# Attention output projection of the second phase: weight layout, its loads and clear, and the accumulating matmuls into the spare PSUM bank

A Trainium2 kernel in raw Bass, reviewed for correctness before it was run.

## The reference

~~~python
import numpy as np
import jax
import jax.numpy as jnp
def _softmax(x, axis=-1):
    return jax.nn.softmax(x, axis=axis)
def _gelu(x):
    return jax.nn.gelu(x, approximate=True)
def _silu(x):
    return jax.nn.silu(x)
def _sigmoid(x):
    return jax.nn.sigmoid(x)
def _layernorm(x, axis=-1, eps=1e-05):
    m = jnp.mean(x, axis=axis, keepdims=True)
    v = jnp.var(x, axis=axis, keepdims=True)
    return (x - m) / jnp.sqrt(v + eps)
def _scatter_add(tgt, idx, src, axis=0):
    return tgt.at[idx].add(src)
def _segment_sum(src, seg, n):
    return jax.ops.segment_sum(src, seg, n)
kernel_name = 'mk_sandwich_d1_jaxref_r8_bacea6'
def setup_inputs(seed: int=0):
    np.random.seed(seed)
    _w = jnp.asarray
    def _L0_attn_setup():
        import jax, jax.numpy as jnp
        import numpy as np
        B, S, D_MODEL = (2, 256, 128)
        NUM_HEADS, ATTN_DIM = (16, 64)
        key = jax.random.key(seed)
        ks = jax.random.split(key, 9)
        scale = 1.0 / np.sqrt(D_MODEL)
        states = jax.random.normal(ks[0], (B, S, D_MODEL), dtype=jnp.float32)
        Wq = jax.random.normal(ks[1], (D_MODEL, NUM_HEADS * ATTN_DIM), dtype=jnp.float32) * scale
        bq = jnp.zeros((NUM_HEADS * ATTN_DIM,), dtype=jnp.float32)
        Wk = jax.random.normal(ks[2], (D_MODEL, NUM_HEADS * ATTN_DIM), dtype=jnp.float32) * scale
        bk = jnp.zeros((NUM_HEADS * ATTN_DIM,), dtype=jnp.float32)
        Wv = jax.random.normal(ks[3], (D_MODEL, NUM_HEADS * ATTN_DIM), dtype=jnp.float32) * scale
        bv = jnp.zeros((NUM_HEADS * ATTN_DIM,), dtype=jnp.float32)
        Wo = jax.random.normal(ks[4], (NUM_HEADS * ATTN_DIM, D_MODEL), dtype=jnp.float32) * scale
        bo = jnp.zeros((D_MODEL,), dtype=jnp.float32)
        return {'states': states, 'Wq': Wq, 'bq': bq, 'Wk': Wk, 'bk': bk, 'Wv': Wv, 'bv': bv, 'Wo': Wo, 'bo': bo}
    _L0_attn_in = _L0_attn_setup()
    def _L0_ffn_setup():
        import jax, jax.numpy as jnp
        import numpy as np
        import math
        D = 128
        H = 16
        E = 8
        TOPK = 2
        LAT = D // 2
        KPH = LAT // H
        HD = D // H
        def _forward(hs, q_w, q_b, k_w, k_b, v_w, v_b, o_w, o_b, router_w, router_b, w1, b1, w2, b2):
            B, S, _ = hs.shape
            Q = (hs @ q_w + q_b).reshape(B, S, H, HD).transpose(0, 2, 1, 3)
            K = (hs @ k_w + k_b).reshape(B, S, H, KPH).transpose(0, 2, 1, 3)
            V = (hs @ v_w + v_b).reshape(B, S, H, KPH).transpose(0, 2, 1, 3)
            scores = jnp.einsum('bhsk,bhtk->bhst', Q[..., :KPH], K) / math.sqrt(KPH)
            attn = jax.nn.softmax(scores, axis=-1)
            ao = jnp.einsum('bhst,bhtv->bhsv', attn, V)
            ao = ao.transpose(0, 2, 1, 3).reshape(B, S, H * KPH)
            ao = jnp.concatenate([ao, jnp.zeros((B, S, D - LAT), ao.dtype)], axis=-1)
            mla_out = ao @ o_w + o_b
            probs = jax.nn.softmax(mla_out @ router_w + router_b, axis=-1)
            topw, topi = jax.lax.top_k(probs, TOPK)
            topw = topw / (topw.sum(-1, keepdims=True) + 1e-08)
            combine = jnp.sum(jax.nn.one_hot(topi, E, dtype=probs.dtype) * topw[..., None], axis=-2)
            h1 = jnp.einsum('bsd,edf->ebsf', mla_out, w1) + b1[:, None, None, :]
            h1 = jax.nn.gelu(h1, approximate=False)
            h2 = jnp.einsum('ebsf,efd->ebsd', h1, w2) + b2[:, None, None, :]
            moe_out = jnp.einsum('bse,ebsd->bsd', combine, h2)
            return hs + 0.3 * moe_out
        key = jax.random.key(seed)
        ks = jax.random.split(key, 16)
        s = 0.02
        inp = {'hidden_states': jax.random.normal(ks[0], (2, 256, D), jnp.float32), 'q_w': jax.random.normal(ks[1], (D, D), jnp.float32) * s, 'q_b': jnp.zeros((D,), jnp.float32), 'k_w': jax.random.normal(ks[2], (D, LAT), jnp.float32) * s, 'k_b': jnp.zeros((LAT,), jnp.float32), 'v_w': jax.random.normal(ks[3], (D, LAT), jnp.float32) * s, 'v_b': jnp.zeros((LAT,), jnp.float32), 'o_w': jax.random.normal(ks[4], (D, D), jnp.float32) * s, 'o_b': jnp.zeros((D,), jnp.float32), 'router_w': jax.random.normal(ks[5], (D, E), jnp.float32) * s, 'router_b': jnp.zeros((E,), jnp.float32), 'w1': jax.random.normal(ks[6], (E, D, 2 * D), jnp.float32) * s, 'b1': jnp.zeros((E, 2 * D), jnp.float32), 'w2': jax.random.normal(ks[7], (E, 2 * D, D), jnp.float32) * s, 'b2': jnp.zeros((E, D), jnp.float32)}
        return inp
    _L0_ffn_in = _L0_ffn_setup()
    _d = {'L0_attn_states': _L0_attn_in['states'], 'L0_attn_Wq': _L0_attn_in['Wq'], 'L0_attn_bq': _L0_attn_in['bq'], 'L0_attn_Wk': _L0_attn_in['Wk'], 'L0_attn_bk': _L0_attn_in['bk'], 'L0_attn_Wv': _L0_attn_in['Wv'], 'L0_attn_bv': _L0_attn_in['bv'], 'L0_attn_Wo': _L0_attn_in['Wo'], 'L0_attn_bo': _L0_attn_in['bo'], 'L0_ffn_q_w': _L0_ffn_in['q_w'], 'L0_ffn_q_b': _L0_ffn_in['q_b'], 'L0_ffn_k_w': _L0_ffn_in['k_w'], 'L0_ffn_k_b': _L0_ffn_in['k_b'], 'L0_ffn_v_w': _L0_ffn_in['v_w'], 'L0_ffn_v_b': _L0_ffn_in['v_b'], 'L0_ffn_o_w': _L0_ffn_in['o_w'], 'L0_ffn_o_b': _L0_ffn_in['o_b'], 'L0_ffn_router_w': _L0_ffn_in['router_w'], 'L0_ffn_router_b': _L0_ffn_in['router_b'], 'L0_ffn_w1': _L0_ffn_in['w1'], 'L0_ffn_b1': _L0_ffn_in['b1'], 'L0_ffn_w2': _L0_ffn_in['w2'], 'L0_ffn_b2': _L0_ffn_in['b2']}
    _x0 = _d['L0_attn_states']
    _d['L0_attn_states'] = jax.random.normal(jax.random.fold_in(jax.random.key(seed), 1), (4, 1024, 128), dtype=_x0.dtype)
    del _x0
    return _d
def reference(L0_attn_states, L0_attn_Wq, L0_attn_bq, L0_attn_Wk, L0_attn_bk, L0_attn_Wv, L0_attn_bv, L0_attn_Wo, L0_attn_bo, L0_ffn_q_w, L0_ffn_q_b, L0_ffn_k_w, L0_ffn_k_b, L0_ffn_v_w, L0_ffn_v_b, L0_ffn_o_w, L0_ffn_o_b, L0_ffn_router_w, L0_ffn_router_b, L0_ffn_w1, L0_ffn_b1, L0_ffn_w2, L0_ffn_b2):
    def _L0_attn_ref(states, Wq, bq, Wk, bk, Wv, bv, Wo, bo):
        import jax, jax.numpy as jnp
        import numpy as np
        B, S, D_MODEL = (2, 256, 128)
        NUM_HEADS, ATTN_DIM = (16, 64)
        b, s, _ = states.shape
        h, d = (NUM_HEADS, ATTN_DIM)
        def proj(W, bias):
            y = jnp.tanh(states @ W + bias)
            return y.reshape(b, s, h, d).transpose(0, 2, 1, 3)
        q, k, v = (proj(Wq, bq), proj(Wk, bk), proj(Wv, bv))
        alpha = jnp.einsum('bhqd,bhkd->bhqk', q, k) / jnp.sqrt(jnp.float32(d))
        causal = jnp.tril(jnp.ones((s, s), dtype=bool))
        alpha = jnp.where(causal, alpha, jnp.finfo(jnp.float32).min)
        alpha = jax.nn.softmax(alpha, axis=-1)
        ctx = jnp.einsum('bhqk,bhkd->bhqd', alpha, v)
        ctx = ctx.transpose(0, 2, 1, 3).reshape(b, s, h * d)
        return jnp.tanh(ctx @ Wo + bo)
    def _L0_ffn_ref(hidden_states, q_w, q_b, k_w, k_b, v_w, v_b, o_w, o_b, router_w, router_b, w1, b1, w2, b2):
        import jax, jax.numpy as jnp
        import numpy as np
        import math
        D = 128
        H = 16
        E = 8
        TOPK = 2
        LAT = D // 2
        KPH = LAT // H
        HD = D // H
        def _forward(hs, q_w, q_b, k_w, k_b, v_w, v_b, o_w, o_b, router_w, router_b, w1, b1, w2, b2):
            B, S, _ = hs.shape
            Q = (hs @ q_w + q_b).reshape(B, S, H, HD).transpose(0, 2, 1, 3)
            K = (hs @ k_w + k_b).reshape(B, S, H, KPH).transpose(0, 2, 1, 3)
            V = (hs @ v_w + v_b).reshape(B, S, H, KPH).transpose(0, 2, 1, 3)
            scores = jnp.einsum('bhsk,bhtk->bhst', Q[..., :KPH], K) / math.sqrt(KPH)
            attn = jax.nn.softmax(scores, axis=-1)
            ao = jnp.einsum('bhst,bhtv->bhsv', attn, V)
            ao = ao.transpose(0, 2, 1, 3).reshape(B, S, H * KPH)
            ao = jnp.concatenate([ao, jnp.zeros((B, S, D - LAT), ao.dtype)], axis=-1)
            mla_out = ao @ o_w + o_b
            probs = jax.nn.softmax(mla_out @ router_w + router_b, axis=-1)
            topw, topi = jax.lax.top_k(probs, TOPK)
            topw = topw / (topw.sum(-1, keepdims=True) + 1e-08)
            combine = jnp.sum(jax.nn.one_hot(topi, E, dtype=probs.dtype) * topw[..., None], axis=-2)
            h1 = jnp.einsum('bsd,edf->ebsf', mla_out, w1) + b1[:, None, None, :]
            h1 = jax.nn.gelu(h1, approximate=False)
            h2 = jnp.einsum('ebsf,efd->ebsd', h1, w2) + b2[:, None, None, :]
            moe_out = jnp.einsum('bse,ebsd->bsd', combine, h2)
            return hs + 0.3 * moe_out
        return _forward(hidden_states, q_w, q_b, k_w, k_b, v_w, v_b, o_w, o_b, router_w, router_b, w1, b1, w2, b2)
    x = L0_attn_states
    x = x + _layernorm(_L0_attn_ref(_layernorm(x, axis=-1), L0_attn_Wq, L0_attn_bq, L0_attn_Wk, L0_attn_bk, L0_attn_Wv, L0_attn_bv, L0_attn_Wo, L0_attn_bo), axis=-1)
    x = x + _layernorm(_L0_ffn_ref(_layernorm(x, axis=-1), L0_ffn_q_w, L0_ffn_q_b, L0_ffn_k_w, L0_ffn_k_b, L0_ffn_v_w, L0_ffn_v_b, L0_ffn_o_w, L0_ffn_o_b, L0_ffn_router_w, L0_ffn_router_b, L0_ffn_w1, L0_ffn_b1, L0_ffn_w2, L0_ffn_b2), axis=-1)
    return x
_drawn_inputs = setup_inputs
def setup_inputs(seed=0):
    import zlib
    import numpy as np
    out = dict(_drawn_inputs(seed))
    spreads = {'L0_attn_bq': (0.0, 0.364),
     'L0_attn_bk': (0.0, 0.8),
     'L0_attn_bv': (0.0, 0.1),
     'L0_attn_bo': (0.0, 0.1),
     'L0_ffn_q_b': (0.0, 0.8),
     'L0_ffn_k_b': (0.0, 0.8),
     'L0_ffn_v_b': (0.0, 0.8),
     'L0_ffn_o_b': (0.0, 0.8),
     'L0_ffn_router_b': (0.0, 0.8),
     'L0_ffn_b1': (0.0, 0.8),
     'L0_ffn_b2': (0.0, 0.8)}
    factors = {'L0_ffn_q_w': 8.0,
     'L0_ffn_k_w': 8.0,
     'L0_ffn_v_w': 8.0,
     'L0_ffn_o_w': 8.0,
     'L0_ffn_router_w': 8.0,
     'L0_ffn_w1': 8.0,
     'L0_ffn_w2': 8.0}
    for name, (base, spread) in spreads.items():
        noise = np.random.default_rng([zlib.crc32(name.encode()), seed]).standard_normal(out[name].shape)
        drawn = base * np.exp(spread * noise) if base else spread * noise
        out[name] = jnp.asarray(drawn.astype(out[name].dtype))
    for name, factor in factors.items():
        out[name] = (out[name] * factor).astype(out[name].dtype)
    return out
~~~

## The kernel before

This version failed with a data race:

~~~text
PsumBankConflict: PSUM bank conflict (core 0): PE WRITE(psum) and the earlier PE WRITE(psum) both use PSUM bank 7, partitions 0-31, and nothing orders them: the earlier instruction is PE instruction #6671 and engine PE is only synchronized with PE instructions through #6656. PSUM collision: two Tensor Engine matmuls from different row tiles (stationary operands at SBUF partitions 0 and 32, tiling mode 32x128) write the same PSUM bank quadrant (partitions 0-127 and 0-127) without ordering. The PE array runs different row tiles of one tiling mode concurrently; on trn2 this is NRT error 1004 (PSUM_COLLISION) at 4 or more fp32 columns per matmul and silently wrong sums at 1-2 columns. Order the two with a semaphore wait, or put them on different banks. (neuron-cc's scheduler fences such pairs, in a pass concourse does not run; Tile serializes the accesses to each PSUM bank.)
Prior Instruction I-7000 :  PE Matmult wait:S[ow_in]>=128 out=[dt.float32@psum_set+3584:[[4096, 128], [1, 128]]] in=[dt.float32@arena_set+7168:[[38400, 32], [1, 128]], dt.float32@arena_set+8208:[[38400, 32], [1, 128]]] start_tensor_calc=True stop_tensor_calc=False tile_size=(32, 128) tile_position=(0, 0) 
Current Instruction I-7001 :  PE Matmult out=[dt.float32@psum_set+3840:[[4096, 128], [1, 128]]] in=[dt.float32@arena_set+1235968:[[38400, 32], [1, 128]], dt.float32@arena_set+1237008:[[38400, 32], [1, 128]]] start_tensor_calc=True stop_tensor_calc=False tile_size=(32, 128) tile_position=(32, 0) 
~~~

Parts that the change does not touch are left out, as marked.

~~~python
from contextlib import ExitStack
import concourse.bass as bass
from concourse import mybir
F32 = mybir.dt.float32
F16 = mybir.dt.float16
BF16 = mybir.dt.bfloat16
U32 = mybir.dt.uint32
ALU = mybir.AluOpType
ACT = mybir.ActivationFunctionType
AX = mybir.AxisListType
P = 128
B, S, D = 4, 1024, 128
T = S // P
NT = B * T
HALF = 512
H1, DH = 16, 64
PAIRS = H1 // 2
N1 = B * PAIRS
WSCALE = 64.0
H2, KD = 16, 4
LAT = H2 * KD
GH = 4
GROUPS = H2 // GH
N2 = B * GROUPS
PARTS = 3
ROWS = 32
TOPROWS = PARTS
PRODUCTS = 6
E, F = 8, 256
FC = F // P
EPS = 1e-5
LOWEST = -3.4e38
CAUSAL = [
# ... lines 34 to 39 left out
WIDTH = [1024, 1024, 1024, 1024, 512]
QSLOT, KSLOT, VSLOT, OSLOT, NSLOT = 0, 2, 4, 7, 9
# ... lines 42 to 56 left out
def build(nc, states, Wq, bq, Wk, bk, Wv, bv, Wo, bo, q_w, q_b, k_w, k_b, v_w, v_b, o_w, o_b,
# ... lines 58 to 60 left out
    q_dram, k_dram, kpm_dram = (nc.dram_tensor(f"latent_{name}", (B, GROUPS, ROWS, GH, S), BF16, kind="Internal").ap()
                                for name in ("q", "k", "kpm"))
    with ExitStack() as ctx:
        def sb(name, shape, dt=F32):
            return ctx.enter_context(nc.sbuf_tensor(name, shape, dt))
        def sem(name):
            return ctx.enter_context(nc.semaphore(name))
# ... lines 68 to 72 left out
        psum = ctx.enter_context(nc.psum_tensor("psum", [P, 8 * HALF], F32))
        def bank(n, count=1):
            return psum[:, n * HALF:(n + count) * HALF]
        X = sb("X", [P, NT, D])
# ... lines 77 to 97 left out
        ARENA, TOP = 38400, 3 * E * F
# ... lines 99 to 110 left out
        ROW_FILLS = 6
# ... lines 112 to 128 left out
        SMALL = 4 + 5 + 2 * KD
# ... lines 130 to 140 left out
        with nc.Block() as block:
            @block.sync
            def _(sp):
# ... lines 144 to 146 left out
                HD = D // H2
# ... lines 148 to 151 left out
                for at, src, step in ((0, q_b, HD), (LAT, k_b, KD)):
                    rows = src.rearrange("(a g j r) -> a g r j", a=1, g=GROUPS, r=step)
                    for g in range(GROUPS):
                        now = slice(at + g * GH * KD, at + (g + 1) * GH * KD)
                        sp.dma_start(b_lat_in[:, now].rearrange("a (d j) -> a d j", d=KD), rows[:, g, 0:KD, :],
                                     allow_slow_non_contiguous=True).then_inc(small_in, 16)
            @block.scalar
            def _(act):
# ... lines 160 to 189 left out
                for t in range(2):
                    half = slice(t * LAT, (t + 1) * LAT)
                    nc.scalar.copy(w_lat[:, half].rearrange("p (g d j) -> p g d j", g=GROUPS, d=KD),
                                   w_lat_in[:, half].rearrange("p (g j d) -> p g d j", g=GROUPS, d=KD)).then_inc(a0s, 1)
                nc.scalar.activation(acc[:, :, :], bo_b[:, :].unsqueeze(1).to_broadcast([P, NT, D]), ACT.Copy, scale=WSCALE
                                     ).then_inc(a0s, 1)
                act.wait_ge(a0s, 6)
            @block.gpsimd
            def _(pool):
# ... lines 199 to 205 left out
                nc.gpsimd.memset(ones, 1.0).then_inc(consts, 1)
                nc.gpsimd.memset(zero_rows[0:ROWS, :], 0.0).then_inc(rows_filled, 1)
                nc.gpsimd.memset(minus_rows[0:ROWS, :], -1.0).then_inc(rows_filled, 1)
                pool.wait_ge(consts, 1)
                nc.gpsimd.tensor_copy(identb[:, :], ident[:, :]).then_inc(consts, 1)
# ... lines 211 to 230 left out
            def _(dve):
# ... lines 232 to 255 left out
                rows = vb_hi.rearrange("p (n c) -> p n c", n=PAIRS)
                nc.vector.tensor_copy(W_all[0:32, :, VSLOT + 2, :], rows[0:32]).then_inc(wlo_done, 1)
                nc.vector.scalar_tensor_tensor(
                    W_all[32:64, :, VSLOT + 2, :], vbias[32:64, :].rearrange("p (n c) -> p n c", n=PAIRS), WSCALE,
                    rows[32:64], ALU.mult, ALU.subtract).then_inc(wlo_done, 1)
                for b in range(B):
                    dve.wait_ge(xt_hi, b + 1)
# ... lines 263 to 305 left out
        SC = bank(0, 4).rearrange("p (s c) -> p s c", s=2)
        PJ = bank(4, 2)
        OUT = bank(6, 2)
# ... lines 309 to 320 left out
        PAIR_DMAS = 3
        SUM_LO, SUM_HI = 4, 7
        NORM_FROM = PAIRS + 2
        NORMED = N1 - NORM_FROM
        PEELED = 4
# ... lines 326 to 366 left out
        with nc.Block() as block:
# ... lines 368 to 394 left out
            def _(pe):
# ... lines 396 to 406 left out
                def values(n, par):
# ... lines 408 to 414 left out
                    for t in range(T):
# ... lines 416 to 419 left out
                        nc.tensor.matmul(o, xT[par][:, 1, tok], w_v[par][:, 0, :], start=False, stop=False)
                        last = nc.tensor.matmul(o, pick_bias, w_v[par][:, 2, :], start=False, stop=True)
                    last.then_inc(vproj_done, 1)
                def scores(n, g, par):
# ... lines 424 to 430 left out
                    for kt, q0, w, c in CAUSAL[g]:
                        for m, (k, q) in enumerate(passes):
                            for s in range(2):
                                rows = slice(s * DH, (s + 1) * DH)
                                last = nc.tensor.matmul(SC[:, s, c:c + w], k[rows, kt * P:(kt + 1) * P], q[rows, q0:q0 + w],
                                                        start=(m == 0), stop=(m == 2), skip_group_check=True)
                    last.then_inc(scores_done, 1)
                def context(n, g, par):
# ... lines 439 to 446 left out
                    for kt, q0, w, c in CAUSAL[g]:
                        first = (g, kt) in ((0, 0), (1, 0))
                        for s in range(2):
                            last = nc.tensor.matmul(
                                OUT[s * DH:(s + 1) * DH, q0:q0 + w], vals[par][:, kt, s * DH:(s + 1) * DH],
                                probs[g][:, s, c:c + w], start=first, stop=(g == 4), skip_group_check=True)
                    last.then_inc(pv_done, 1)
                def denominators(n, par):
# ... lines 455 to 458 left out
                    for half in range(2):
                        now = slice(half * HALF, (half + 1) * HALF)
                        for s in range(2):
                            last = nc.tensor.matmul(PJ[s * DH:(s + 1) * DH, now], ones, sums[par][:, s, now],
                                                    start=True, stop=True, skip_group_check=True)
                        last.then_inc(den_done, 1)
                def output(n, par):
# ... lines 466 to 511 left out
            def _(act):
# ... lines 513 to 568 left out
                for dram, first in ((q_dram, zero_rows), (k_dram, minus_rows), (kpm_dram, zero_rows)):
                    for rows, src in ((slice(0, TOPROWS), first), (slice(TOPROWS + PRODUCTS * KD, ROWS), zero_rows)):
                        count = (rows.stop - rows.start) * GH
                        act.dma_start(dram[:, :, rows, :, :].rearrange("b g r j t -> (r j) (b g) t"),
                                      src[0:count, :].unsqueeze(1).to_broadcast([count, N2, S])).then_inc(rows_set, 16)
                value_tanh(0, 0)
# ... lines 575 to 720 left out
                        scale_ctx(i - 1, 1 - par)
                low_part(0, 0, 0)
                low_part(0, 1, 0)
                each_pair(dve, pair)
                ahead = Steps(dve, d2)
                last_sums(N1 - 1, 1)
                low_ctx(N1 - 2, 0)
                read_denominators(N1 - 1)
                invert(N1 - 1)
                spread(N1 - 1)
                scale_ctx(N1 - 1, 1)
                dve.wait_ge(tile_added, 2 * T)
                input_moments(ahead, 0)
                low_ctx(N1 - 1, 1)
                add_output(N1 - 2)
                input_moments(ahead, 1)
                add_output(N1 - 1)
                inputs(dve, 0)
                inputs(dve, 1)
        top = Arena(ARENA - TOP, ARENA)
        experts_in = top.take(E * F).rearrange("p (e f) -> p e f", e=E)
        w1_parts, w2_parts = (top.take(E * F, F16).rearrange("p (e h f) -> p e h f", e=E, h=2) for _ in range(2))
        experts_got, w_split = sem("experts_got"), sem("w_split")
        a2 = Arena()
        lat_vals = a2.take(NT * LAT).rearrange("p (t c) -> p t c", t=NT)
        q_rows, k_rows, kpm_rows = ([a2.take(S // 2, BF16) for _ in range(2)] for _ in range(3))
        v_cols = [a2.take(T * GH * ROWS).rearrange("p (t j c) -> p t j c", t=T, j=GH) for _ in range(2)]
        ow_rows = a2.take(GROUPS * D).rearrange("p (g d) -> p g d", g=GROUPS)
        out_norm, outT = a2.take(HALF // 2), a2.take(HALF // 2)
        out_rden = a2.take(2 * HALF // 2 // ROWS)
        aoT = a2.take(GROUPS * HALF).rearrange("p (g h c) -> p g h c", g=GROUPS, h=2)
        half_tops = a2.take(2 * T * GH).rearrange("p (k t j) -> p k t j", k=2, t=T)
        tops = a2.take(T * GH).rearrange("p (t j) -> p t j", t=T)
        top_rest = a2.take(T * GH).rearrange("p (t j) -> p t j", t=T)
        top_parts = a2.take(T * P // 2, BF16).rearrange("p (t j r) -> p t j r", t=T, j=GH)
        gap = a2.take(S).rearrange("p (i c) -> p i c", i=2)
        e_probs = [a2.take(S) for _ in range(4)]
        hsT, hs_now = a2.take(S), a2.take(S)
        qk, qk_rest, kpm, kpm_rest = (a2.take(S) for _ in range(4))
        qk_part = [a2.take(S // 2, BF16) for _ in range(PARTS)]
        kpm_part = [a2.take(S // 2, BF16) for _ in range(PARTS)]
        LEFT = NT - NORMED
        left_mv = a2.take(LEFT * 2).rearrange("p (t c) -> p t c", t=LEFT)
        left_rstd = a2.take(LEFT)
        left_tanh, left_stats, left_pow, left_normed, left_added = (
            sem("left_tanh"), sem("left_stats"), sem("left_pow"), sem("left_normed"), sem("left_added"))
        hsT_ps, hsT_ready, qk_ps, lv_ps = sem("hsT_ps"), sem("hsT_ready"), sem("qk_ps"), sem("lv_ps")
        qk_ready, rest_ready, lv_ready = sem("qk_ready"), sem("rest_ready"), sem("lv_ready")
        part_ready = [sem(f"part_ready{c}") for c in range(PARTS)]
        kpm_ready, kpm_rest_ready = sem("kpm_ready"), sem("kpm_rest_ready")
        kpm_part_ready = [sem(f"kpm_part_ready{c}") for c in range(PARTS)]
        parts_out, states_in = sem("parts_out"), sem("states_in")
        STORES = 3 * PARTS
        cols_clear, cols_set, tops_clear, ow_clear, norm_clear, acc_set = (
            sem("cols_clear"), sem("cols_set"), sem("tops_clear"), sem("ow_clear"), sem("norm_clear"), sem("acc_set"))
        ow_in = sem("ow_in")
        qk_in = [sem(f"qk_in{m}") for m in range(2)]
        kpm_in = [sem(f"kpm_in{m}") for m in range(2)]
# ... lines 779 to 786 left out
        SLOT = [bank(0, 2), bank(2, 2), bank(4, 2)]
        OT, SPARE = bank(6), bank(7)
        ITEMS = 32
        LEAD = 24
        ABS = (2, 5, 8, 11, 14)
        TOPS_PER, GAPS_PER = ITEMS - len(ABS), len(ABS)
        SHIFT_AT = 13
        TOPS1_AT, TOPS0_AT = 11, 27
        TURN1_AT, INVERT1_AT, SCALED1_AT, TURN0_AT, SCALED0_AT = 2, 4, 12, 18, 24
        HELD = {TURN1_AT: (), TURN1_AT + 1: (0, 1), TURN0_AT: (), TURN0_AT + 1: (16, 17)}
        PROJECT_AT, LAST_PROJECT_AT = (14, 20), 26
        HS_AT, QK_AT, LV_AT = (0, 3), (6, 9), 14
# ... lines 799 to 839 left out
        KROWS = slice(0, P)
        with nc.Block() as block:
            @block.sync
            def _(sp):
                RUNS_Q = ((0, 1, 3), (3, 2, 2), (4, 1, 1))
                RUNS_K = ((2, 1, 3), (0, 5, 2), (1, 1, 1))
                def store(b, g, c, dram, run, rows, part):
                    first, step, count = run
                    at = slice(first, first + step * (count - 1) + 1, step)
                    v = dram[b, g:g + 1, TOPROWS:TOPROWS + PRODUCTS * KD, :, :] if isinstance(b, int) else \
                        dram[bass.ds(b, 1), g, TOPROWS:TOPROWS + PRODUCTS * KD, :, :]
                    v = v.rearrange("o (p d) j t -> (o d j) p t", d=KD)[:, at, :]
                    sp.dma_start(v, part[rows + g * KD * GH:rows + (g + 1) * KD * GH, :].unsqueeze(1).to_broadcast(
                        [KD * GH, count, S])).then_inc(parts_out, 16)
                def store_part(b, g, c):
                    wait_apart(sp, part_ready[c], b + 1)
                    store(b, g, c, q_dram, RUNS_Q[c], 0, qk_part[c])
                    store(b, g, c, k_dram, RUNS_K[c], LAT, qk_part[c])
                def store_kpm(b, g, c):
                    wait_apart(sp, kpm_part_ready[c], b + 1)
                    store(b, g, c, kpm_dram, RUNS_K[c], LAT, kpm_part[c])
                def load(b, gi):
                    par = gi % 2
                    for dst, src, got in ((q_rows, q_dram, qk_in), (k_rows, k_dram, qk_in), (kpm_rows, kpm_dram, kpm_in)):
                        for j in range(GH):
                            v = src[b, gi:gi + 1, :, j, :] if isinstance(b, int) else src[bass.ds(b, 1), gi, :, j, :]
                            sp.dma_start(dst[par][ROWS * j:ROWS * (j + 1), :], v.rearrange("o r t -> (o r) t")
                                         ).then_inc(got[par], 16)
                def load_ow():
                    sp.wait_ge(ow_clear, 1)
                    rows = o_w[0:LAT, :].rearrange("(g j d) n -> j d g n", g=GROUPS, j=GH)
                    for j in range(GH):
                        for quarter in range(2):
                            at = ROWS * (2 * (j % 2) + quarter) + KD * (j // 2)
                            sp.dma_start(ow_rows[at:at + KD, :, :], rows[j, :, :, :]).then_inc(ow_in, 16)
                def group(b, gi, last=False):
                    n = number(b, gi)
                    if not last:
                        if at_least(n, 1):
                            wait_apart(sp, sc_done, ITEMS * n)
                        if gi == GROUPS - 1:
                            wait_apart(sp, parts_out, 16 * STORES * GROUPS * (b + 2))
                        load(*after(b, gi))
                    if is_first(n):
                        for g in range(2, GROUPS):
                            for c in range(PARTS):
                                store_part(0, g, c)
                                store_kpm(0, g, c)
                        load_ow()
                        sp.dma_start(experts_in, w1.rearrange("e d f -> d e f")).then_inc(experts_got, 16)
                        sp.wait_ge(parts_out, 16 * STORES * GROUPS)
                    if prepares(b) and gi == 0:
                        wait_apart(sp, hs_ready, b + 2)
                        if at_least(b, 1):
                            wait_apart(sp, hsT_ps, 2 * b + 2)
                        sp.dma_start(hs_now.rearrange("p (t d) -> p t d", t=T), batch_tiles(hs, b + 1, 0, T)
                                     ).then_inc(states_in, 16)
                    if prepares(b) and gi in (1, 2):
                        for c in ((0,), (1, 2))[gi - 1]:
                            for g in range(GROUPS):
                                store_part(b + 1, g, c)
                            for g in range(GROUPS):
# ... lines 902 to 918 left out
            def _(pe):
                def turn_states(src, h, dst):
                    for t in range(GH):
                        last = nc.tensor.transpose(dst[:, t * P:(t + 1) * P], src[:, GH * h + t, :], ident[:, :])
                    last.then_inc(hsT_ps, 1)
                def queries_keys(h, dst):
                    nc.tensor.matmul(dst, w_lat[:, :], hsT[:, h * HALF:(h + 1) * HALF], start=True, stop=True
                                     ).then_inc(qk_ps, 1)
                def latent_values():
                    for t in range(T):
                        last = nc.tensor.matmul(SPARE[:, t * LAT:(t + 1) * LAT], hsT[:, t * P:(t + 1) * P],
                                                w_lv[:, :], start=True, stop=True, skip_group_check=True)
                    last.then_inc(lv_ps, 1)
                def scores(par, u, dst):
                    h, kt, pr = u // 16, u % 16 // 2, u % 2
                    for i in range(2):
                        rows = slice(ROWS * (2 * pr + i), ROWS * (2 * pr + i + 1))
                        last = nc.tensor.matmul(dst[:, i * HALF:(i + 1) * HALF], k_rows[par][rows, kt * P:(kt + 1) * P],
                                                q_rows[par][rows, h * HALF:(h + 1) * HALF], start=True, stop=True)
                    last.then_inc(sc_done, 1)
                def values(n, par, u):
# ... lines 940 to 945 left out
                    for i in range(2):
                        for quarter in range(2):
                            c, at = 2 * i + quarter, i * HALF + quarter * HALF // 2
                            last = nc.tensor.matmul(
                                OT[ROWS * c:ROWS * (c + 1), h * HALF // 2:(h + 1) * HALF // 2],
                                v_cols[par][:, kt, 2 * pr + i, :], e_probs[u % 4][:, at:at + HALF // 2],
                                start=(kt == 0 and pr == 0), stop=(kt == T - 1 and pr == 1), skip_group_check=True)
                    last.then_inc(ov_done, 1)
                def maxima(n, par, m, dst):
                    qt, pr, kh = m // 4, m // 2 % 2, m % 2
                    k, at = (kpm_rows[par], 1 - kh) if is_abs(n, m) else (k_rows[par], kh)
                    for i in range(2):
                        rows = slice(ROWS * (2 * pr + i), ROWS * (2 * pr + i + 1))
                        last = nc.tensor.matmul(dst[:, i * HALF:(i + 1) * HALF], q_rows[par][rows, qt * P:(qt + 1) * P],
                                                k[rows, at * HALF:(at + 1) * HALF], start=True, stop=True)
                    last.then_inc(mx_done, 1)
                def rows_here(n, m, par, pair):
                    if m == 0:
                        pe.wait_ge(qk_in[par], 16 * 2 * GH * pair)
                    if m == (0 if is_first(n) else 2 * ABS[0]):
                        pe.wait_ge(kpm_in[par], 16 * GH * pair)
                def turn_tops(n, h):
                    pe.wait_ge(parts_ready, 2 * n + h + 1)
                    for t in range(GH):
                        last = nc.tensor.transpose(SPARE.bitcast(BF16)[:, t * P:(t + 1) * P],
                                                   top_parts[:, GH * h + t, :, :].rearrange("p j r -> p (j r)"), identb[:, :])
                    last.then_inc(topT_done, 1)
                def project(b, h, step):
                    if step == 0:
                        pe.wait_ge(ao_ready, 2 * (GROUPS * b + GROUPS - 1) + h + 1)
                        pe.wait_ge(ow_in, 16 * 2 * GH)
                    parity = step // 2
                    for g in (0, 1) if step % 2 == 0 else (2, 3):
                        for t in (0, 2, 1, 3):
                            at = ROWS * (2 * parity + t // 2)
                            last = nc.tensor.matmul(SPARE[:, t * P:(t + 1) * P],
                                                    aoT[at:at + ROWS, g, h, t % 2 * P:(t % 2 + 1) * P],
                                                    ow_rows[at:at + ROWS, g, :], start=(g == 0 and parity == 0),
                                                    stop=(g == GROUPS - 1 and parity == 1), skip_group_check=True)
                    if step == 3:
                        last.then_inc(proj_done, 1)
                def spare(b, gi, u, last):
                    n = number(b, gi)
                    prep = gi == 1 and prepares(b)
                    add = gi == 0 and at_least(b, 1)
                    if prep and u in HS_AT:
                        h = HS_AT.index(u)
                        if h == 0:
                            pe.wait_ge(states_in, 16 * (b + 1))
                        else:
                            pe.wait_ge(hsT_ready, 2 * b + 3)
                        turn_states(hs_now.rearrange("p (t d) -> p t d", t=T), h, SPARE)
                    if prep and u in QK_AT:
                        h = QK_AT.index(u)
                        if h == 0:
                            pe.wait_ge(hsT_ready, 2 * b + 4)
                        else:
                            pe.wait_ge(qk_ready, 2 * b + 3)
                        queries_keys(h, SPARE)
                    if u == TOPS1_AT:
                        if prep:
                            pe.wait_ge(qk_ready, 2 * b + 4)
                        turn_tops(n, 1)
                    if prep and u == LV_AT:
                        pe.wait_ge(tops_ready, 2 * n + 2)
                        latent_values()
# ... lines 1012 to 1079 left out
                pe.wait_ge(proj_added, 2 * B - 1)
                for step in range(4):
                    project(B - 1, 1, step)
            @block.scalar
            def _(act):
# ... lines 1085 to 1089 left out
                def queries_keys(b, h):
                    act.wait_ge(qk_ps, 2 * b + h + 1)
                    if h == 0:
                        act.wait_ge(rest_ready, b)
                        act.wait_ge(kpm_ready, b)
                    nc.scalar.activation(qk[:, h * HALF:(h + 1) * HALF], SPARE, ACT.Identity, bias=b_lat[:, 0:1]
                                         ).then_inc(qk_ready, 1)
                def exp(n, u, src):
                    act.wait_ge(sc_done, ITEMS * n + u + 1)
                    upto(act, ov_done, ITEMS * n + u - 3)
                    nc.scalar.activation(e_probs[u % 4], src, ACT.Exp, scale=KD ** -0.5).then_inc(e_done, 1)
                def difference(n, m, src, before):
                    act.wait_ge(mx_done, ITEMS * n + m + 1)
# ... lines 1103 to 1110 left out
                def group(b, gi, last=False):
                    n = number(b, gi)
                    for u in range(ITEMS):
# ... lines 1114 to 1117 left out
                        if gi == 1 and prepares(b):
                            for h in range(2):
                                if u == HS_AT[h] + 1:
                                    states(b + 1, h, SPARE)
                                if u == QK_AT[h] + 1:
                                    queries_keys(b + 1, h)
# ... lines 1124 to 1141 left out
            def _(pool):
                def take_values(b, gi):
                    n = number(b, gi)
                    at = gi * GH * KD
                    v = batch_tiles(lat_vals, b, 0, T)
                    wait_apart(pool, lv_ready, b + 1)
                    if at_least(n, 2):
                        wait_apart(pool, ov_done, ITEMS * (n - 1))
                    for a in range(2):
                        src = v[:, :, at + 2 * KD * a:at + 2 * KD * (a + 1)].rearrange("p t (j d) -> p t j d", d=KD)
                        last = nc.gpsimd.tensor_copy(v_cols[gi % 2][:, :, 2 * a:2 * a + 2, KD * a:KD * (a + 1)], src)
                    last.then_inc(v_ready, 1)
                def split_tops(n, h):
                    now = slice(GH * h, GH * (h + 1))
                    k = 2 * n + h + 1
                    if at_least(n, 1):
# ... lines 1158 to 1167 left out
                def scale_outputs(n, h):
                    k = 2 * n + h + 1
                    wait_apart(pool, out_inverted, k)
                    if at_least_reg(k, 2):
                        wait_apart(pool, ao_ready, k - 1)
                    v = outT.rearrange("p (b r) -> p b r", r=ROWS)[:, :, 0:2 * KD].rearrange("p b (a d) -> p b a d", d=KD)
                    o = out_norm.rearrange("p (b r) -> p b r", r=ROWS)[:, :, 0:2 * KD].rearrange("p b (a d) -> p b a d", d=KD)
                    r = out_rden.rearrange("p (b a) -> p b a", a=2).unsqueeze(3).to_broadcast([P, HALF // 2 // ROWS, 2, KD])
                    nc.gpsimd.tensor_tensor(o, v, r, ALU.mult).then_inc(out_scaled, 1)
                def at_least_reg(k, n):
# ... lines 1178 to 1201 left out
                def third_parts(b):
# ... lines 1203 to 1205 left out
                    nc.gpsimd.tensor_tensor(kpm_part[2][KROWS, :], kpm_rest[KROWS, :], kpm_part[1][KROWS, :], ALU.subtract
                                            ).then_inc(kpm_part_ready[2], 1)
                def split_experts(k, step):
                    parts = (w1_parts, w2_parts)[k]
                    pool.wait_ge(experts_got, 16 * (k + 1))
                    pool.wait_ge(w_split, 3 * k + step)
                    if step == 0:
                        nc.gpsimd.tensor_scalar(experts_in, experts_in, WSCALE, None, ALU.mult).then_inc(w_split, 1)
                    elif step == 1:
                        nc.gpsimd.tensor_copy(parts[:, :, 0, :], experts_in).then_inc(w_split, 1)
                    else:
# ... lines 1217 to 1222 left out
                        take_values(*after(b, gi))
                    if at_least(n, 1):
                        scale_outputs(n - 1, 1)
                    split_tops(n, 1)
                    if prepares(b) and gi == 1:
                        key_sums(b + 1)
                        first_parts(b + 1)
                    if prepares(b) and gi == 2:
                        third_parts(b + 1)
                    if final:
                        split_experts(*((0, 0), (0, 2), (1, 0), (1, 2))[gi])
                    scale_outputs(n, 0)
                    if not last:
                        split_tops(n + 1, 0)
                    if prepares(b) and gi == 1:
                        second_parts(b + 1)
                    if final and not last and gi != 1:
                        split_experts(gi // 2, 1)
                nc.gpsimd.memset(half_tops.rearrange("p k t j -> p (k t j)"), LOWEST).then_inc(tops_clear, 1)
                nc.gpsimd.memset(top_parts.rearrange("p t j r -> p (t j r)").bitcast(F32), 0.0).then_inc(tops_clear, 1)
                pool.wait_ge(left_stats, 1)
                nc.gpsimd.tensor_scalar(left_rstd, left_mv[:, :, 1], EPS, None, ALU.add).then_inc(left_pow, 1)
                pool.wait_ge(left_pow, 1)
                nc.gpsimd.tensor_tensor(left_rstd, left_rstd, mhalf[:, 0:LEFT], ALU.pow).then_inc(left_pow, 1)
                for v in v_cols:
                    nc.gpsimd.memset(v.rearrange("p t j c -> p (t j c)"), 0.0).then_inc(cols_clear, 1)
                nc.gpsimd.memset(out_norm, 0.0).then_inc(norm_clear, 1)
                nc.gpsimd.memset(ow_rows.rearrange("p g d -> p (g d)"), 0.0).then_inc(ow_clear, 1)
                pool.wait_ge(cols_clear, 2)
                for v in v_cols:
                    for a in range(2):
                        nc.gpsimd.memset(v[:, :, 2 * a:2 * a + 2, 2 * KD + a:2 * KD + a + 1], 1.0).then_inc(cols_set, 1)
                input_deviation(pool, 2)
                input_deviation(pool, 3)
                pool.wait_ge(left_added, 1)
                nc.gpsimd.tensor_copy(acc[:, NORMED:, :], wide(ob_b[:, :], LEFT)).then_inc(acc_set, 1)
                pool.wait_ge(cols_set, 4)
                pool.wait_ge(norm_clear, 1)
                pool.wait_ge(tops_clear, 2)
                take_values(0, 0)
                split_tops(0, 0)
                each_group(pool, group)
            @block.vector
            def _(dve):
                steps = Steps(dve, d2)
                def read_item(n, m, src):
                    qt, pr, kh = m // 4, m // 2 % 2, m % 2
                    if m % 16 == 0 and at_least(n, 1):
                        dve.wait_ge(parts_ready, 2 * n - 1 + m // 16)
                    if not is_abs(n, m):
                        dve.wait_ge(mx_done, ITEMS * n + m + 1)
                        nc.vector.tensor_reduce(half_tops[:, kh, qt, 2 * pr:2 * pr + 2],
                                                src.rearrange("p (i c) -> p i c", i=2), AX.X, ALU.max).then_inc(top_done, 1)
                    elif kh == 1:
                        wait_apart(dve, gap_ready, gaps_by(n, m))
# ... lines 1278 to 1284 left out
                    if m % 16 == 15:
                        now = slice(GH * (m // 16), GH * (m // 16 + 1))
                        dve.wait_ge(top_done, tops_by(n, m))
                        nc.vector.tensor_tensor(tops[:, now, :], half_tops[:, 0, now, :], half_tops[:, 1, now, :], ALU.max
                                                ).then_inc(top_found, 1)
                def lower_queries(n, par, h):
                    dve.wait_ge(topT_done, 2 * n + h + 1)
                    v = q_rows[par][:, h * HALF:(h + 1) * HALF]
                    nc.vector.tensor_tensor(v, SPARE.bitcast(BF16)[:, 0:HALF], v, ALU.add).then_inc(tops_ready, 1)
                def turn_outputs(n, h):
                    k = 2 * n + h + 1
# ... lines 1296 to 1299 left out
                def invert_outputs(n, h):
                    dve.wait_ge(out_turned, 2 * n + h + 1)
                    nc.vector.reciprocal(out_rden.rearrange("p (b a) -> p b a", a=2),
                                         outT.rearrange("p (b r) -> p b r", r=ROWS)[:, :, 2 * KD:2 * KD + 2]
                                         ).then_inc(out_inverted, 1)
                def turn_back(b, gi, h):
                    dve.wait_ge(out_scaled, 2 * number(b, gi) + h + 1)
                    if at_least(b, 1):
                        dve.wait_ge(proj_done, 2 * b - 1 + h)
                    nc.vector.transpose(aoT[:, gi, h, :], out_norm).then_inc(ao_ready, 1)
                def add_projected(b, h):
                    dve.wait_ge(proj_done, 2 * b + h + 1)
                    v = batch_tiles(acc, b, GH * h, GH)
                    nc.vector.tensor_tensor(v, SPARE.rearrange("p (t c) -> p t c", t=GH), v, ALU.add).then_inc(proj_added, 1)
                def latent_values(b):
                    dve.wait_ge(lv_ps, b + 1)
                    nc.vector.tensor_tensor(batch_tiles(lat_vals, b, 0, T), SPARE.rearrange("p (t c) -> p t c", t=T),
                                            wide(vb_b[:, :]), ALU.add).then_inc(lv_ready, 1)
                def group(b, gi, last=False):
# ... lines 1319 to 1386 left out
                dve.wait_ge(ao_ready, 2 * N2 - 1)
                v, o = (x.rearrange("p (b r) -> p b r", r=ROWS)[:, :, 0:2 * KD].rearrange("p b (a d) -> p b a d", d=KD)
                        for x in (outT, out_norm))
                nc.vector.tensor_tensor(o, v, out_rden.rearrange("p (b a) -> p b a", a=2).unsqueeze(3).to_broadcast(
                    [P, HALF // 2 // ROWS, 2, KD]), ALU.mult).then_inc(out_scaled, 1)
                turn_back(B - 1, GROUPS - 1, 1)
                add_projected(B - 1, 1)
        a4 = Arena()
        TC = P // E
# ... lines 1396 to 1413 left out
        HP = [bank(0, 2), bank(2, 2)]
        YP = [bank(4, 2), bank(6, 2)]
        LOGITS = [bank(n)[:, 0:T * E] for n in (4, 6, 5, 7)]
        TURNED = [*YP, *HP]
# ... lines 1418 to 1431 left out
        LOWS_SHARED = 3
        BIASES_AT = 2
        HT = T // 2
# ... lines 1435 to 1447 left out
        with nc.Block() as block:
# ... lines 1449 to 1474 left out
            def _(pe):
# ... lines 1476 to 1479 left out
                def route(b):
                    pe.wait_ge(mT_ready, b + 1)
                    pe.wait_ge(mhi_ready, b % 2 + 1)
                    for t in range(T):
                        last = nc.tensor.matmul(LOGITS[b][:, t * E:(t + 1) * E], mT_b[b][:, t * P:(t + 1) * P],
                                                w_router[:, :], start=True, stop=True, skip_group_check=True)
                    last.then_inc(lg_ps, 1)
                def hidden(e, par, b, first):
# ... lines 1488 to 1531 left out
                def bias(b):
# ... lines 1533 to 1537 left out
                    for half in range(2):
                        first = at + half * T // 2
                        last = nc.tensor.matmul(YP[(b + 1) % 2][:, half * HALF:(half + 1) * HALF], cT[:, k * P:(k + 1) * P],
                                                b2_diag[:, first:first + T // 2, :].rearrange("p t d -> p (t d)"),
                                                start=True, stop=True)
                    last.then_inc(b2_done, 1)
                def expert(e, par, biases=False):
# ... lines 1545 to 1551 left out
                for b in range(B):
                    route(b)
                hidden(0, 0, 0, True)
                hidden(0, 0, 1, False)
                output(0, 0, 0)
# ... lines 1557 to 1561 left out
                bias(0)
                expert(1, 1, biases=True)
                with pe.Fori(1, E // 2) as k:
                    for par in range(2):
# ... lines 1566 to 1635 left out
            def _(dve):
                steps = Steps(dve, d4)
                def step(ins):
                    steps.done(ins)
                    steps.now()
# ... lines 1641 to 1725 left out
_INS = ["L0_attn_states", "L0_attn_Wq", "L0_attn_bq", "L0_attn_Wk", "L0_attn_bk", "L0_attn_Wv", "L0_attn_bv",
# ... lines 1727 to 1729 left out
def kernel(**inputs):
# ... lines 1731 to 1735 left out
    for name in _INS:
        a = np.ascontiguousarray(inputs[name])
        arrays[f"in_{name}"] = a
        args.append(nc.dram_tensor(f"in_{name}", a.shape, mybir.dt.from_np(a.dtype), kind="ExternalInput").ap())
    out = nc.dram_tensor("out_x", (B, S, D), F32, kind="ExternalOutput").ap()
# ... lines 1741 to 1744 left out
~~~

## The change

The output projection is rebuilt so that every matmul contracts over all 128 partitions instead of a 32-row tile, which removes concurrent row tiles writing one PSUM bank. `ow_rows` now holds two copies of the weights, one per query quarter, each zero outside the rows of its own quarter. One full-height matmul per token tile and head group then selects the right rows of `aoT`. Each of the four steps handles one head group and accumulates into `SPARE`.

~~~diff
--- before.py
+++ after.py
@@ -744,9 +744,9 @@
         a2 = Arena()
         lat_vals = a2.take(NT * LAT).rearrange("p (t c) -> p t c", t=NT)
         q_rows, k_rows, kpm_rows = ([a2.take(S // 2, BF16) for _ in range(2)] for _ in range(3))
         v_cols = [a2.take(T * GH * ROWS).rearrange("p (t j c) -> p t j c", t=T, j=GH) for _ in range(2)]
-        ow_rows = a2.take(GROUPS * D).rearrange("p (g d) -> p g d", g=GROUPS)
+        ow_rows = a2.take(2 * GROUPS * D).rearrange("p (k g d) -> p k g d", k=2, g=GROUPS)
         out_norm, outT = a2.take(HALF // 2), a2.take(HALF // 2)
         out_rden = a2.take(2 * HALF // 2 // ROWS)
         aoT = a2.take(GROUPS * HALF).rearrange("p (g h c) -> p g h c", g=GROUPS, h=2)
         half_tops = a2.take(2 * T * GH).rearrange("p (k t j) -> p k t j", k=2, t=T)
@@ -870,9 +870,9 @@
                     rows = o_w[0:LAT, :].rearrange("(g j d) n -> j d g n", g=GROUPS, j=GH)
                     for j in range(GH):
                         for quarter in range(2):
                             at = ROWS * (2 * (j % 2) + quarter) + KD * (j // 2)
-                            sp.dma_start(ow_rows[at:at + KD, :, :], rows[j, :, :, :]).then_inc(ow_in, 16)
+                            sp.dma_start(ow_rows[at:at + KD, quarter, :, :], rows[j, :, :, :]).then_inc(ow_in, 16)
                 def group(b, gi, last=False):
                     n = number(b, gi)
                     if not last:
                         if at_least(n, 1):
@@ -973,16 +973,12 @@
                 def project(b, h, step):
                     if step == 0:
                         pe.wait_ge(ao_ready, 2 * (GROUPS * b + GROUPS - 1) + h + 1)
                         pe.wait_ge(ow_in, 16 * 2 * GH)
-                    parity = step // 2
-                    for g in (0, 1) if step % 2 == 0 else (2, 3):
-                        for t in (0, 2, 1, 3):
-                            at = ROWS * (2 * parity + t // 2)
-                            last = nc.tensor.matmul(SPARE[:, t * P:(t + 1) * P],
-                                                    aoT[at:at + ROWS, g, h, t % 2 * P:(t % 2 + 1) * P],
-                                                    ow_rows[at:at + ROWS, g, :], start=(g == 0 and parity == 0),
-                                                    stop=(g == GROUPS - 1 and parity == 1), skip_group_check=True)
+                    for t in range(GH):
+                        last = nc.tensor.matmul(SPARE[:, t * P:(t + 1) * P], aoT[:, step, h, t % 2 * P:(t % 2 + 1) * P],
+                                                ow_rows[:, t // 2, step, :], start=(step == 0),
+                                                stop=(step == GROUPS - 1), skip_group_check=True)
                     if step == 3:
                         last.then_inc(proj_done, 1)
                 def spare(b, gi, u, last):
                     n = number(b, gi)
@@ -1246,9 +1242,9 @@
                 nc.gpsimd.tensor_tensor(left_rstd, left_rstd, mhalf[:, 0:LEFT], ALU.pow).then_inc(left_pow, 1)
                 for v in v_cols:
                     nc.gpsimd.memset(v.rearrange("p t j c -> p (t j c)"), 0.0).then_inc(cols_clear, 1)
                 nc.gpsimd.memset(out_norm, 0.0).then_inc(norm_clear, 1)
-                nc.gpsimd.memset(ow_rows.rearrange("p g d -> p (g d)"), 0.0).then_inc(ow_clear, 1)
+                nc.gpsimd.memset(ow_rows.rearrange("p k g d -> p (k g d)"), 0.0).then_inc(ow_clear, 1)
                 pool.wait_ge(cols_clear, 2)
                 for v in v_cols:
                     for a in range(2):
                         nc.gpsimd.memset(v[:, :, 2 * a:2 * a + 2, 2 * KD + a:2 * KD + a + 1], 1.0).then_inc(cols_set, 1)
~~~

## The check

The check is the build for the chip, then a run in the instruction-level simulator with its race detector on. The run must end, and the outputs must be finite and agree with the reference within bounds. The ways it can end:

A. it passes
B. a data race: two accesses to the same memory (SBUF, PSUM or DRAM) that nothing orders, a PSUM bank conflict among them
C. a semaphore race: a wait that different increments can meet, or an increment or clear that is not ordered with a wait and can change what the wait sees
D. deadlock or hang: instructions wait on each other for ever, whether the build finds the cycle, the simulator stops, or the run times out
E. NaN or inf turns up in an output or on the way
F. wrong values: finite, but they differ from the reference by more than the check allows
G. a read of memory that was never written or still holds another tile's data, or an access out of bounds
H. the build refuses the kernel: no space, an operand or instruction that the hardware rules do not allow, or a check of the builder such as low-precision accumulation
I. the chip stops the program with an error

## The review, before the run

**Row tiles and PE ordering.** The old conflict came from stationary operands at partitions 0 and 32 writing bank 7. Now `aoT[:, step, h, ...]` and `ow_rows[:, t // 2, step, :]` span all partitions. The projection has one row tile, so the reported conflict is gone.

**Layout.** `values` puts head j = 2·pr + i, quarter c, at partitions 32·(2i + c) + 4·pr + d. `load_ow` writes `at = ROWS * (2 * (j % 2) + quarter) + KD * (j // 2)`, which agrees. Token tile t of a half lies in quarter t // 2, columns (t % 2)·128. Copy k = t // 2 is nonzero only in that quarter's rows, so the other quarter contributes zero. Source `rows[j]` and the destination are both [4, 4, 128].

**Uninitialised data.** The memset covers all 1024 words of `ow_rows`. `turn_back` writes all 128 partitions of `aoT` from `out_norm`, whose unused columns were cleared. No NaN meets a zero weight.

**Semaphores.** SP waits on `ow_clear` before the loads. Eight DMAs give 8·16 = 128, equal to `pe.wait_ge(ow_in, 16 * 2 * GH)`. `ao_ready` reaches 2·(4b+3)+h+1 once all four groups of a half are in place. `turn_back` waits for `proj_done` ≥ 2b−1+h, exactly the count after project(b−1, h). `proj_done` still rises once per half, at step 3.

**Space.** `ow_rows` grows from 512 to 1024 words at arena offset 7168, so `aoT` moves from 8208 to 8720. The visible `a2` takes end near 25774. The expert region starts at 38400 − 6144 = 32256. Only the omitted lines could change that.

**Accumulation in bank 7: the least trusted place.** `SPARE` is one bank holding four 128-column regions. Each region accumulates over four steps, with t inside the step:

`for t in range(GH): ... start=(step == 0), stop=(step == GROUPS - 1), skip_group_check=True`

All four matmuls of step 0 carry `start`. The PSUM page of the Trainium skill says a first matmul clears the written-bits of its whole 2 KiB bank in every quadrant it writes, not just its own columns. Each of these matmuls writes all four quadrants. Tracing the bits:

- Step 0, t=0: columns 0–127 written, bits set.
- Step 0, t=1: bank bits cleared; only columns 128–255 set.
- Step 0, t=2: cleared again; only 256–383 set.
- Step 0, t=3: cleared again; only 384–511 set.
- Step 1, t=0, 1, 2: no start and bits clear, so each overwrites its step-0 product. t=3 adds.
- Steps 2 and 3: every region adds.

Three of four token tiles therefore end with groups 1+2+3 and lose group 0, heads 0–3. This repeats for every half, hitting 24 of 32 token tiles. `add_projected` adds the short sum to `acc`, which feeds the router and the experts.

The loss is large: four of sixteen heads disappear from `mla_out`, and top-2 routing can change. All values stay finite. `skip_group_check=True` suppresses any group complaint, and the matmuls are in order on one engine, so no race report is expected.

The phase-1 `context` starts only at `(g, kt) in ((0, 0), (1, 0))`, and `values` keeps simultaneous groups in separate quadrants. Neither protection exists here. The old code had the same flags, but it stopped at the conflict between its first two projection matmuls, so it never tested these sums. Starting only at `step == 0 and t == 0` would leave the other three regions' bits clear for their first overwrite.

**Others.** Single-shot users of `SPARE`, such as `latent_values`, start and stop in one matmul and are safe.

Chances: A 9%, B 7%, C 1%, D 2%, E 1%, F 76%, G 2%, H 1%, I 1%.

Forecast: F

## The result

The version gave wrong values.

~~~text
output 0 (4, 1024, 128): relative error 1.608e-01 (under 2e-2 is asked for); farthest at (1, 312, 49): -0.9625434875488281 for 2.3159022331237793
~~~

## The repair

A later version passed the same check. Against the failing version:

~~~diff
--- before.py
+++ after.py
@@ -968,22 +968,23 @@
                     pe.wait_ge(parts_ready, 2 * n + h + 1)
                     for t in range(GH):
                         last = nc.tensor.transpose(SPARE.bitcast(BF16)[:, t * P:(t + 1) * P],
                                                    top_parts[:, GH * h + t, :, :].rearrange("p j r -> p (j r)"), identb[:, :])
                     last.then_inc(topT_done, 1)
                 def project(b, h, step):
                     if step == 0:
                         pe.wait_ge(ao_ready, 2 * (GROUPS * b + GROUPS - 1) + h + 1)
                         pe.wait_ge(ow_in, 16 * 2 * GH)
-                    for t in range(GH):
-                        last = nc.tensor.matmul(SPARE[:, t * P:(t + 1) * P], aoT[:, step, h, t % 2 * P:(t % 2 + 1) * P],
-                                                ow_rows[:, t // 2, step, :], start=(step == 0),
-                                                stop=(step == GROUPS - 1), skip_group_check=True)
+                    for g in range(GROUPS):
+                        last = nc.tensor.matmul(SPARE[:, step * P:(step + 1) * P],
+                                                aoT[:, g, h, step % 2 * P:(step % 2 + 1) * P],
+                                                ow_rows[:, step // 2, g, :], start=(g == 0), stop=(g == GROUPS - 1),
+                                                skip_group_check=True)
                     if step == 3:
                         last.then_inc(proj_done, 1)
                 def spare(b, gi, u, last):
                     n = number(b, gi)
                     prep = gi == 1 and prepares(b)
                     add = gi == 0 and at_least(b, 1)
                     if prep and u in HS_AT:
                         h = HS_AT.index(u)
                         if h == 0:
~~~

## Why

**The fault.** The lines at fault are in `project`:

`for t in range(GH):` with `start=(step == 0), stop=(step == GROUPS - 1), skip_group_check=True`

The output `SPARE[:, t * P:(t + 1) * P]` is one of four 128-column regions of a single bank, `bank(7)`. Each region is a sum over four head groups, one per `step`. All four sums are therefore open at the same time, in the same bank and on all 128 partitions, and each begins with its own `start`.

The PSUM page of the Trainium skill says that a starting matmul clears the written-bits of the whole 2 KiB bank in every quadrant it writes. The data stays. A later matmul without `start` overwrites where the bit is clear and adds where it is set.

Order of events in one call sequence for a half:

- Step 0, t=0 writes columns 0–127 and sets their bits.
- Step 0, t=1 clears the bank's bits and sets only 128–255. t=2 and t=3 do the same for their own columns.
- After step 0, only columns 384–511 still have their bits set.
- Step 1, t=0, 1 and 2 find clear bits and replace the group-0 product. t=3 adds.
- Steps 2 and 3 add everywhere.

Three token tiles of four hold groups 1+2+3 only, so heads 0–3 are missing. This repeats in each of the eight halves. `add_projected` adds the short sum to `acc`. In the reference, this projection's result feeds the router and the experts.

Every value stays finite and the matmuls run in order on one engine, so the run ends with only the comparison failing: relative error 1.608e-01 against 2e-2. The farthest element is at row 312. If tiles follow sequence order, that is token tile 2, in the first half and one of the three that lose a group. The tile mapping in `batch_tiles` is left out, so this is only consistent with the fault.

**The repair.** The repaired `project` makes `step` the token tile and loops `for g in range(GROUPS)` inside it, with `start=(g == 0), stop=(g == GROUPS - 1)`.

The set of sixteen matmuls per half is the same as before: same operands, same output region, same flag for each (tile, group) pair. Only the issue order differs. Each region now finishes before the next one starts. The next `start` clears bits of finished regions, but their data stays, and nothing accumulates onto them afterwards.

This cures the sums; nothing was relaxed, and `skip_group_check=True` was already there. The passing run therefore also clears the rest of the change: the two-copy `ow_rows`, its eight loads, its clear, and the `ow_in`, `ao_ready` and `proj_done` counts are the same in both versions.

An alternative the PSUM page supports is to keep the loop order and start only at `step == 0 and t == 0` (not run).

**Not settled.** The run does not show how much of the 0.16 comes directly from the missing heads and how much from changed top-2 routing. No dump of the bank is shown. The version before the change also started four interleaved sums in this bank, but it stopped at the bank conflict, so its sums were never compared.

## On a chip

Yes. The PSUM page reports, as measured on trn2, that a second starting matmul clears the first group's bits across the bank, so the first group's next matmul overwrites its partial sum and no error is raised. The chip would silently lose head group 0 in three token tiles of four.

## The review in hindsight

The review was right, and the deciding step was the bit-by-bit trace of bank 7: "Step 1, t=0, 1, 2: no start and bits clear, so each overwrites its step-0 product." It treated the clear as covering the whole bank and all quadrants, not just the columns written, and carried that through to the lost heads and the short sum in `acc`. It also closed the layout, the memset and the semaphore counts by lines, and the passing repair left all of those unchanged.

One small looseness: "The old code had the same flags" is not literal. The old condition was `start=(g == 0 and parity == 0)`. The hazard is the same, since all four token tiles started before any of them had finished.

## What to carry to other kernels

When several accumulations share a PSUM bank and quadrant, write out the order of their starting matmuls and track the written-bits of the whole bank, not only the columns each one writes. Disjoint columns do not protect an open sum from another sum's start. Check that each sum is finished before the next one starts, or that the only start is on the first matmul issued in that bank and quadrant; in the second case check also that the sums use disjoint columns (disjoint partitions within one quadrant are not enough) and that the starting matmul writes every quadrant the other sums use. Do this again whenever a change reorders or re-tiles accumulating matmuls, above all where `skip_group_check=True` is set.
